# A change to a kernel

A Trainium2 kernel in raw Bass. Each change is traced through the code before it is run; then its result is given, and at the end why.

## The inputs

From the reference program:

~~~python
kernel_name = 'mk_vit_tower_d1_tok_img256_r4_9300f0'
~~~

The reference program's inputs, by name, type and shape:

~~~text
x: float32 [4, 1, 1024, 64]
L0_tok_d_gamma_batched: float32 [1024, 1024]
L0_tok_Wq: float32 [64, 64]
L0_tok_bq: float32 [64]
L0_tok_Wk: float32 [64, 64]
L0_tok_bk: float32 [64]
L0_tok_Wv: float32 [64, 64]
L0_tok_bv: float32 [64]
L0_tok_Wo: float32 [64, 64]
L0_tok_bo: float32 [64]
L0_tok_prelu_a: float32 []
L0_attn_Wx: float32 [64, 128]
L0_attn_bx: float32 [128]
L0_attn_Wbc: float32 [64, 256]
L0_attn_bbc: float32 [256]
L0_attn_Wd: float32 [64, 128]
L0_attn_bd: float32 [128]
L0_attn_Wy: float32 [128, 64]
L0_attn_by: float32 [64]
L0_ffn_gate_w: float32 [64, 16]
L0_ffn_gate_b: float32 [16]
L0_ffn_w1: float32 [16, 64, 128]
L0_ffn_w2: float32 [16, 64, 128]
L0_ffn_w3: float32 [16, 128, 64]
~~~

## The kernel

This version passes the check below. Parts that the changes do not touch are left out, as marked.

~~~python
from contextlib import ExitStack
import concourse.bass as bass
from concourse import mybir
F32 = mybir.dt.float32
BF16 = mybir.dt.bfloat16
I32 = mybir.dt.int32
ALU = mybir.AluOpType
ACT = mybir.ActivationFunctionType
AX_X = mybir.AxisListType.X
PE_ENGINE = mybir.EngineType.PE
SP_ENGINE = mybir.EngineType.SP
P = 128
NB, T, D = 4, 1024, 64
CH = 128
NE, HID = 16, 128
HALVES, UNITS = 2, 4
LAST = UNITS - 1
BH = NB // HALVES
CW = T // 2
JT = T // P
UT = BH * CW // P
TT = UT // BH
STEPS = JT
ALL_STEPS = UNITS * STEPS
DENSE_UNIT = 3
ROUTED_UNITS = (0, 1, 2)
PARTS = len(ROUTED_UNITS)
GB = 4
PAIRS = GB // 2
OWN = NE
OWN_GROUPS = OWN // GB
SHARED = 2 * UT
GROUPS = (OWN + SHARED) // GB
ROUTED = PARTS * GROUPS
def part_of(u):
    return ROUTED_UNITS.index(u)
def part_and_group(n):
    return divmod(n, GROUPS)
SHARED_NO = {n: i for i, n in enumerate(n for n in range(ROUTED) if part_and_group(n)[1] >= OWN_GROUPS)}
SHARED_AT = {i: n for n, i in SHARED_NO.items()}
DENSE = 2 * NE
ALL_GROUPS = ROUTED + DENSE
ALL_PAIRS = ALL_GROUPS // 2
EPS = 1e-5
LAST_TILES = 4
COMBINES = UT // LAST_TILES
D0, X0, B0, C0, SSMCOLS = 0, 128, 256, 384, 512
BK, BQ, BX, BB, BC, BD, PRELU, BO, BY, NVEC = 0, 1, 2, 3, 4, 5, 6, 7, 8, 9
NEG_A, NEG_BO, HALF_BD, NDER = 0, 1, 2, 3
VW, VB, VO, VCOLS = 0, 128, 256, 320
CG = P + 2 * NE
BEAT = {
    "relu": (1, 1), "sq1": (2, 2), "std1": (2, 4), "tanh_table": (6, 4), "turned": (4, 4), "tanh": (14, 6),
    "keep": (15, 11), "half": (21, 21), "sqrt_table": (14, 15), "sq2": (18, 18), "std2": (18, 18), "h": (20, 21),
    "center1": (2, 2), "turn": (5, 6), "d": (7, 7), "x": (8, 8), "b": (10, 12), "c": (12, 14), "out": (15, 16),
    "center2": (16, 17), "turn_h": (21, 19), "count": (24, 21), "owner_row": (28, 14), "prelu": (0, 0),
    "var1": (0, 3), "scale1": (5, 4), "xs": (9, 10), "bx": (11, 12), "scan0": (12, 14), "scan1": (12, 15),
    "read": (13, 15), "residual": (14, 15), "var2": (17, 18), "scale2": (18, 18), "rows2": (18, 1),
    "logits": (19, 18), "mark0": (19, 19), "one0": (22, 19), "mark1": (22, 20), "one1": (22, 21), "place": (26, 24),
    "slots": (26, 24), "spread": (26, 27), "owners": (31, 35), "weights": (24, 22), "dispatch": (4, 22),
}
ROUTING = ("count", "owner_row", "place", "slots", "spread", "owners")
DENSE_WORK = ("dispatch",)
MIX_LAG = 1
MIX_BUFS = 3
PV_LAG = 3
UB = 2 * STEPS
BEATS = UNITS * UB - 2 + PV_LAG + max(last for _, last in BEAT.values()) + 1
FIRST_PROJ_BEAT = 2
PROJ1_BEATS = {5: "V", 7: "K0", 8: "Q0", 9: "K1", 10: "Q1"}
GATE_W_BEAT = 12
SLOT_BUFS = 2
ACT_BUFS = 4
WEIGHTS_AFTER = (-2, -2, -2, -2, 1, 3, 3, 6, 7, 7, 8, 8)
GIVEN_PAIR = 6
FIRST_SPREAD = 8
X_PAIR = 4
FFN_BEAT = 62
FFN_RATES = (4, 4, 0, 1, 1, 0, 2, 1, 1, 0, 2, 0, 1, 0, 1, 0, 0, 0, 1, 2, 1, 2, 4, 0, 3, 0, 1)
POOL_ORDER = ("s0", "s1", "s2", "g0", "g1", "g2")
PIECES = 4
WEIGHT_BUFS = 8
RES_BUFS = 2
SPLIT = 3
LEAD = 2
DENSE_RUNS = (0, 0, 0, 32)
FIRST_TURN = 18
def items():
    order, e = [], 0
    for r, n in enumerate(DENSE_RUNS):
        order += [("dense", k) for k in range(e, e + n)]
        e += n
        if r < PARTS:
            order += [("routed", g) for g in range(r * GROUPS, (r + 1) * GROUPS)]
    return order
ITEMS = items()
ROUTED_POS = [ITEMS.index(("routed", g)) for g in range(ROUTED)]
DENSE_POS = [ITEMS.index(("dense", k)) for k in range(DENSE)]
COMBINE_AFTER = (11, 13, 15, 17, 21, 24)
WARM = 30
def unit_end(u):
    return UB * (u + 1) - 2 + PV_LAG
def due(name, m):
    units = ROUTED_UNITS if name in ROUTING else (DENSE_UNIT,) if name in DENSE_WORK else range(UNITS)
    return [u for u in units if m - unit_end(u) == BEAT[name][u == LAST]]
def scores_at(m):
    step = m // 2 if m % 4 == 2 else (m + 1) // 2
    return [step] if m % 4 in (2, 3) and 0 < step < ALL_STEPS else []
def pv_at(m):
    step = 2 * (m // 4 - 1) + m % 4
    return [step] if m % 4 < 2 and 0 <= step < ALL_STEPS else []
def piece_at(n):
    return n // PIECES - LEAD, n % PIECES
def expert_pieces_at(m):
    k = m - FFN_BEAT
    if not 0 <= k < len(FFN_RATES):
        return []
    first = sum(FFN_RATES[:k])
    return [piece_at(i) for i in range(first, first + FFN_RATES[k])]
def routed_pair(i):
    kind, g = ITEMS[2 * i] if 0 <= i < ALL_PAIRS else ("", 0)
    return g // 2 if kind == "routed" else None
END_AT = tuple(DENSE_POS[(c + 1) * NE - 1] // 2 + 1 for c in range(2))
TURN_AT = (max(END_AT[0] + 1, FIRST_TURN), END_AT[1])
ADD_AT = (TURN_AT[0] + 1, TURN_AT[1])
EARLY_PIECES = sum(len(expert_pieces_at(m)) for m in range(BEATS))
def out_order():
    order = []
    routed = [(u, m) for u in ROUTED_UNITS for m in range(COMBINES)]
    for n in range(ALL_PAIRS + 2):
        order += [part for part, at in zip(routed, COMBINE_AFTER) if at == n]
        if n in ADD_AT:
            order.append((DENSE_UNIT, ADD_AT.index(n)))
    return order
OUT_ORDER = out_order()
def build_layer(nc, xT, dgT, wqk, vecs, wssm, wgate, rows, wvo, wy, w12, w3, out):
    with ExitStack() as ctx:
        def sb(name, shape, dt=F32):
            return ctx.enter_context(nc.sbuf_tensor(name, shape, dt))
        def sem(name):
            return ctx.enter_context(nc.semaphore(name))
        slots_dram = [nc.dram_tensor(f"slots{r}", [GROUPS * GB * P, D], F32).ap() for r in range(PARTS)]
        results_dram = [nc.dram_tensor(f"results{r}", [GROUPS * GB * P, D], F32).ap() for r in range(PARTS)]
        xs = sb("xs", [P, HALVES, T])
        kq = sb("kq", [P, HALVES, 2, T])
        dg = sb("dg", [P, 2, JT, CW])
        v = sb("v", [P, HALVES, JT, BH, D])
        mixed = sb("mixed", [P, MIX_BUFS, BH, CW])
        hT = sb("hT", [P, 2, CW])
        squares = sb("squares", [P, UT, D])
        n1 = sb("n1", [P, UT, D])
        n2 = sb("n2", [P, 2, UT, D])
        nT = sb("nT", [P, CW])
        relu_neg = nT
        stats = sb("stats", [P, 2, 3, UT])
        tnh = sb("tnh", [P, BH, CW])
        keep = sb("keep", [P, BH, CW])
        drive = sb("drive", [P, BH, CW])
        read = tnh
        state = sb("state", [P, BH, 2, CW])
        h = sb("h", [P, UNITS, UT, D])
        wqk_sb = sb("wqk_sb", [P, 2 * P])
        wssm_sb = sb("wssm_sb", [P, SSMCOLS])
        wgate_sb = sb("wgate_sb", [P, 2 * NE])
        cg = sb("cg", [P, CG])
# ... lines 166 to 180 left out
        before = sb("before", [P, P], BF16)
# ... lines 182 to 186 left out
        zeros = sb("zeros", [P, 256])
        logits = sb("logits", [P, UT, NE])
        best = sb("best", [P, 2, UT])
        top = sb("top", [P, 2, UT, NE])
# ... lines 191 to 204 left out
        weight = sb("weight", [P, UNITS, UT, 2])
        slots = sb("slots", [P, SLOT_BUFS, 2 * GB, D])
        slots_t = sb("slots_t", [P, 2, 2 * PAIRS, P])
        silu = sb("silu", [P, 2, 2, PAIRS * P])
# ... lines 209 to 211 left out
        nT2 = sb("nT2", [P, CW])
        dispatch = sb("dispatch", [P, 2, UT, NE])
        pick = xs[:, 0, :].bitcast(BF16).rearrange("p (e m) -> p e m", e=NE)
        spare_xs = xs[:, 1, :].bitcast(BF16)
# ... lines 216 to 220 left out
        ring = ctx.enter_context(nc.psum_tensor("ring", [P, 4, CW], F32))
        acc = ctx.enter_context(nc.psum_tensor("acc", [P, CW], F32))
        side = ctx.enter_context(nc.psum_tensor("side", [P, 2, CW], F32))
        turn = ctx.enter_context(nc.psum_tensor("turn", [P, CW], F32))
# ... lines 225 to 249 left out
        slot_done, owner_done = sem("slot_done"), sem("owner_done")
        spread_done, owner_row = sem("spread_done"), sem("owner_row")
        diff_done, half_done = sem("diff_done"), sem("half_done")
        raw_taken, scale_done = sem("raw_taken"), sem("scale_done")
# ... lines 254 to 269 left out
        def unit_of(u):
            return u // 2, u % 2
        def load_of_dg(th, j):
            return ld_dg[4 * th + j // 2]
        def rows_b(b):
            return slice(b * D, (b + 1) * D)
        def slots_bank(i):
            return ring[:, i, :] if i < 2 else acc[:, :]
        result_bank = turn[:, :]
        sum_bank = side[:, 0, 0:CW // 2]
        x_bank = side[:, 0, :]
        given_bank = side[:, 1, :]
        def spread_bank(e):
            if e % 2 == 1:
                return side[:, 1, :]
            return side[:, 0, :] if e < NE // 2 else acc[:, :]
        def turned_sum(c):
            return side[:, 1, 0:GB * D]
        def cg_tiles():
            return side[:, :, 0:2 * CG].rearrange("p k (t c) -> p k t c", c=CG)
        def count_bank(u):
            return turn[:, 0:(UT + 1) * NE]
        def owner_bank(u):
            return turn[0:1, CW - SHARED:CW]
        def own_expert(block):
            return NE - 1 - block
        def hidden_banks(n):
            return ring[:, 2 * (n % 2):2 * (n % 2) + 2, :]
        def tiles(bank):
            return bank.rearrange("p (i d) -> p i d", d=D)
        KQ_ORDER = ("K0", "Q0", "K1", "Q1")
        def kq_bank(hh, name):
            if hh == 0:
                return side[:, 0 if name[0] == "K" else 1, :]
            return {"K0": turn[:, :], "Q0": side[:, 0, :], "K1": side[:, 1, :], "Q1": turn[:, :]}[name]
        def v_bank(hh, c):
            return (turn[:, :], acc[:, :])[c] if hh == 0 else side[:, c, :]
        def kq_part(hh, name):
            c = int(name[1])
            return kq[:, hh, 0 if name[0] == "K" else 1, c * CW:(c + 1) * CW]
        @block.sync
        def _(sp):
            def load_x(hh, c):
                sp.dma_start(xs[:, hh, c * CW:(c + 1) * CW],
                             xT[hh * BH:(hh + 1) * BH, :, c * CW:(c + 1) * CW].rearrange("b d t -> (b d) t")
                             ).then_inc(ld_x[hh][c], 16)
            def load_dg(th, jj):
                sp.dma_start(dg[:, th, 2 * jj:2 * jj + 2, :],
                             dgT[2 * jj * P:(2 * jj + 2) * P, th * CW:(th + 1) * CW]
                             .rearrange("(a p) t -> p a t", p=P)).then_inc(ld_dg[4 * th + jj], 16)
# ... lines 320 to 340 left out
            def load_slots(i):
                r, g = part_and_group(2 * i)
                if g == 0:
                    sp.wait_ge(scattered[r], 16 * 2 * UT)
                if i >= SLOT_BUFS:
                    sp.wait_ge(sturned, i - SLOT_BUFS + 1)
                sp.dma_start(slots[:, i % SLOT_BUFS, :, :],
                             slots_dram[r][g * GB * P:(g + 2) * GB * P, :]
                             .rearrange("(n p) c -> p n c", p=P)).then_inc(ld_slots[i % SLOT_BUFS], 16)
            def load_weights(k):
                r, g = part_and_group(SHARED_AT[k])
                if g == OWN_GROUPS:
                    sp.wait_ge(owner_done, r + 1)
                _, owner = nc.values_load_multi_w_load_instructions(
                    owner_i[0:1, k * GB:(k + 1) * GB], engines=[SP_ENGINE], min_val=0, max_val=NE - 1,
                    skip_runtime_bounds_check_because="the owner of a block is at most NE - 1")
                if k >= WEIGHT_BUFS:
                    sp.wait_ge(hid_done, ROUTED_POS[SHARED_AT[k - WEIGHT_BUFS]] + 1)
                for j in range(GB):
                    sp.dma_start(w12_shared[rows_b(j % 2), k % WEIGHT_BUFS, j // 2, :],
                                 w12[bass.ds(owner[j] * D, D), :]).then_inc(ld_shared[k % WEIGHT_BUFS], 16)
# ... lines 362 to 369 left out
            def out_tiles(u, i0, n_tiles, b):
                hh, c = unit_of(u)
                t0, nt = c * TT + i0 // BH, n_tiles // BH
                sp.dma_start(
                    out[hh * BH + b, t0 * P:(t0 + nt) * P, :].rearrange("(t p) d -> p t d", p=P),
                    h[:, u, i0:i0 + n_tiles, :].rearrange("p (t b) d -> p t b d", b=BH)[:, :, b, :]).then_inc(out_done, 16)
            done = 0
            for u, m in OUT_ORDER:
                if u == DENSE_UNIT:
                    sp.wait_ge(summed, m + 1)
                else:
                    done += 1
                    sp.wait_ge(combined, done)
# ... lines 383 to 386 left out
        def _(pool):
            n = [0]
            def link(ins):
                n[0] += 1
                ins.then_inc(consts_pool, 1)
                pool.wait_ge(consts_pool, n[0])
# ... lines 393 to 425 left out
            def scatter(u):
                r = part_of(u)
                pool.wait_ge(zeroed, 16 * PARTS)
                pool.wait_ge(norm_done[1], u + 1)
                pool.wait_ge(slot_done, r + 1)
                for i in range(UT):
                    for k in range(2):
                        pool.indirect_dma_start(
                            out=slots_dram[r], out_offset=bass.IndirectOffsetOnAxis(ap=slot_i[:, r, k, i:i + 1], axis=0),
                            in_=n2[:, u % 2, i, :], in_offset=None).then_inc(scattered[r], 16)
            def gather(u):
                r = part_of(u)
                for i in range(RES_BUFS):
                    pool.wait_ge(stored[i], 16 * ((r + 1) * GROUPS // 2 // RES_BUFS))
                for i in range(UT):
                    for k in range(2):
                        pool.indirect_dma_start(
                            out=back_v[:, r, i, k, :], out_offset=None, in_=results_dram[r],
                            in_offset=bass.IndirectOffsetOnAxis(ap=slot_i[:, r, k, i:i + 1], axis=0)
                        ).then_inc(gathered[r * COMBINES + i // LAST_TILES], 16)
            for name in POOL_ORDER:
                u = int(name[1])
                if name[0] == "s":
                    scatter(u)
                else:
                    gather(u)
        @block.scalar
        def _(s):
            def take_kq(hh, name):
                n = 4 * hh + KQ_ORDER.index(name)
                s.wait_ge(kq_proj, n + 1)
                col = BK if name[0] == "K" else BQ
                s.activation(kq_part(hh, name), kq_bank(hh, name), ACT.Identity, bias=vec[:, col:col + 1]).then_inc(kq_done, 1)
            def relus(u):
                s.wait_ge(pv_done, (u + 1) * STEPS)
                if u >= 1:
                    s.wait_ge(c_done, u)
                if u >= 2:
                    s.wait_ge(h2_done, u - 1)
                s.activation(hT[:, u % 2, :], acc[:, :], ACT.Relu, bias=vec[:, BO:BO + 1]).then_inc(relu_done, 1)
                s.activation(relu_neg[:, :], acc[:, :], ACT.Relu, scale=-1.0, bias=der[:, NEG_BO:NEG_BO + 1]).then_inc(relu_done, 1)
            def norm_squares(which, u):
# ... lines 468 to 474 left out
                rows_ = (turn[:, :], n2[:, u % 2].rearrange("p i d -> p (i d)"))[which]
                if u == LAST:
                    s.activation(squares[:, :, :].rearrange("p i d -> p (i d)"), rows_, ACT.Square).then_inc(squared[which], 1)
                    return
                for i in range(UT):
                    last = s.activation(squares[:, i, :], rows_[:, i * D:(i + 1) * D], ACT.Square, accum_out=stats[:, which, 0, i:i + 1])
                last.then_inc(var_done[which], 1)
            def take_raw(u):
                s.wait_ge(cen_done[1], u + 1)
                if u >= 2:
                    s.wait_ge(scattered[part_of(u - 2)], 16 * 2 * UT)
                s.activation(n2[:, u % 2].rearrange("p (k t b) d -> p k t (b d)", k=2, b=BH), cg_tiles()[:, :, :, 0:P],
                             ACT.Copy).then_inc(raw_taken, 1)
            def norm_std(which, u):
                s.wait_ge(var_done[which], u + 1)
                s.activation(stats[:, which, 1, :], stats[:, which, 0, :], ACT.Sqrt, scale=1.0 / D,
                             bias=eps[:, 0:1]).then_inc(std_done[which], 1)
            def scale_rows(u):
                s.wait_ge(scale_done, u + 1)
                s.wait_ge(raw_taken, u + 1)
                for i in range(UT):
                    last = s.activation(n2[:, u % 2, i, :], n2[:, u % 2, i, :], ACT.Copy, scale=stats[:, 1, 2, i:i + 1])
                last.then_inc(norm_done[1], 1)
            def load_table(u, n, func):
                s.activation(spare[:, 4 * u + n:4 * u + n + 1], eps[:, :], func)
            def take_turned(u):
                s.wait_ge(turned, u + 1)
                s.activation(nT[:, :], turn[:, :], ACT.Copy).then_inc(nT_done, 1)
            def take_d(u):
                s.wait_ge(d_done, u + 1)
                if u >= 1:
                    s.wait_ge(wy_done, u)
                    s.wait_ge(scan_done, 2 * u)
                s.activation(tnh[:, :, :], side[:, :, :], ACT.Tanh, scale=0.5, bias=der[:, HALF_BD:HALF_BD + 1]).then_inc(tanh_done, 1)
                s.wait_ge(tanh_done, u + 1)
                s.activation(drive[:, :, :], tnh[:, :, :], ACT.Copy, scale=0.5, bias=0.5).then_inc(sig_done, 1)
            def take_keep(u):
                s.activation(keep[:, :, :], tnh[:, :, :], ACT.Copy, scale=-0.5, bias=0.5).then_inc(keep_done, 1)
            def take_h(u):
                s.wait_ge(h2_done, u + 1)
                s.activation(h[:, u].rearrange("p i d -> p (i d)"), side[:, 1, :], ACT.Copy).then_inc(h_done, 1)
            def take_x(u):
                s.wait_ge(x_turned, 1)
                s.activation(nT2[:, :], x_bank, ACT.Copy).then_inc(nT2_done, 1)
            def take_given():
                s.wait_ge(given_turned, 1)
                s.activation(given_t[:, :], given_bank, ACT.Copy).then_inc(given_done, 1)
            def take_sum(c):
                s.wait_ge(res_done, DENSE_POS[(c + 1) * NE - 1] + 1)
                s.activation(sum_t[:, c, :], sum_bank, ACT.Copy).then_inc(sum_done, 1)
            def half_tanhs(u):
                s.wait_ge(diff_done, u + 1)
                s.activation(half_tanh[:, u], diff[:, u], ACT.Tanh, scale=0.5).then_inc(half_done, 1)
            def take_slots(i):
                s.wait_ge(sturned, i + 1)
                if i >= 2:
                    s.wait_ge(hid_done, ROUTED_POS[2 * (i - 2) + 1] + 1)
                s.activation(slots_t[:, i % 2].rearrange("p n c -> p (n c)"), slots_bank(i), ACT.Copy).then_inc(sin_done, 1)
            def silus(n):
                s.wait_ge(hid_done, n + 1)
                if n >= 2:
                    s.wait_ge(act_done, n - 1)
                s.activation(silu[:, n % 2], hidden_banks(n)[:, :, 0:PAIRS * P], ACT.Silu).then_inc(silu_done, 1)
            def take_result(i):
                s.wait_ge(res_done, ROUTED_POS[2 * i + 1] + 1)
                if i >= RES_BUFS:
                    s.wait_ge(stored[i % RES_BUFS], 16 * (i // RES_BUFS))
                s.activation(res[:, i % RES_BUFS].rearrange("p n d -> p (n d)"), result_bank, ACT.Copy).then_inc(res_read, 1)
                r, g = part_and_group(2 * i)
                s.wait_ge(res_read, i + 1)
                s.dma_start(results_dram[r][g * GB * P:(g + 2) * GB * P, :]
                            .rearrange("(n p) d -> p n d", p=P), res[:, i % RES_BUFS]).then_inc(stored[i % RES_BUFS], 16)
            def expert_piece(i, piece):
                if piece == 0 and routed_pair(i + 1) is not None:
                    take_slots(routed_pair(i + 1))
                if piece in (1, 2) and 0 <= i < ALL_PAIRS:
                    silus(2 * i + piece - 1)
                if piece == 1 and i == X_PAIR:
                    take_x(DENSE_UNIT)
                if piece == 1 and i == GIVEN_PAIR:
                    take_given()
                if piece == 3:
                    if routed_pair(i - 1) is not None:
                        take_result(routed_pair(i - 1))
                    if i in END_AT:
                        take_sum(END_AT.index(i))
# ... lines 561 to 569 left out
            for m in range(BEATS):
# ... lines 571 to 587 left out
                for u in due("rows2", m):
                    if u < LAST:
                        scale_rows(u)
                for u in due("tanh_table", m):
# ... lines 592 to 607 left out
        def _(pe):
            def warm_up(n):
                for i in range(n):
                    pe.matmul(ring[:, 0, 0:P], ones[:, :], ones[:, :], start=True, stop=True)
            def project_kq(hh, name):
# ... lines 613 to 615 left out
                if hh == 0 and c == 1:
                    pe.wait_ge(kq_done, 1 if name == "K1" else 2)
                if hh == 1 and name == "K0":
                    pe.wait_ge(v_done, 1)
# ... lines 620 to 623 left out
                pe.wait_ge(ld_x[hh][c], 16)
                w0 = 0 if name[0] == "K" else P
                pe.matmul(kq_bank(hh, name), wqk_sb[:, w0:w0 + P], xs[:, hh, c * CW:(c + 1) * CW],
                          start=True, stop=True).then_inc(kq_proj, 1)
            def project_v(hh, c):
                pe.wait_ge(wv_done, 2 if c == 0 else 3)
                if hh == 1:
                    pe.wait_ge(kq_done, 4)
                pe.wait_ge(ld_x[hh][c], 16)
                for j in range(JT // 2):
                    x0 = c * CW + j * P
                    mm = pe.matmul(v_bank(hh, c)[:, j * P:(j + 1) * P], xs[:, hh, x0:x0 + P], wv[:, :], start=True, stop=True)
                mm.then_inc(v_proj, 1)
# ... lines 637 to 666 left out
            def center1(u):
                pe.wait_ge(prelu_done, u + 1)
                if u == 0:
                    pe.wait_ge(kq_done, 8)
                else:
                    pe.wait_ge(nT_done, u)
                if u >= 2:
# ... lines 674 to 679 left out
            def turn_norm(u):
                pe.wait_ge(norm_done[0], u + 1)
                rows_ = n1[:, :, :].rearrange("p (t b) d -> p t (b d)", b=BH)
                for t in range(TT):
                    mm = pe.transpose(turn[:, t * P:(t + 1) * P], rows_[:, t, :], ident[:, :])
                mm.then_inc(turned, 1)
            def product(col, done):
                for b in range(BH):
                    mm = pe.matmul(side[:, b, :], wssm_sb[rows_b(b), col:col + CH], nT[rows_b(b), :], start=True, stop=True)
                mm.then_inc(done, 1)
            def product_d(u):
                pe.wait_ge(nT_done, u + 1)
                if u == 0:
                    pe.wait_ge(ld_small, 64)
                    pe.wait_ge(kq_done, 8)
                    pe.wait_ge(gate_w_done, 1)
                else:
                    pe.wait_ge(logits_done, u)
                    pe.wait_ge(h_done, u)
                product(D0, d_done)
            def product_x(u):
                pe.wait_ge(tanh_done, u + 1)
                product(X0, x_done)
            def product_b(u):
                pe.wait_ge(xs_done, u + 1)
                product(B0, b_done)
            def product_c(u):
                pe.wait_ge(bx_done, u + 1)
                product(C0, c_done)
            def ssm_out(u):
                pe.wait_ge(read_done, u + 1)
                for b in range(BH):
                    mm = pe.matmul(side[rows_b(b), 0, :], wy_sb[:, :], read[:, b, :], start=True, stop=True)
                mm.then_inc(wy_done, 1)
            def center2(u):
                pe.wait_ge(hT2_done, u + 1)
                for t in range(TT):
                    mm = pe.matmul(side[:, t // 2, t % 2 * CG:(t % 2 + 1) * CG], hT[:, u % 2, t * P:(t + 1) * P], cg[:, :],
                                   start=True, stop=True)
                mm.then_inc(cen_done[1], 1)
            def turn_h(u):
                pe.wait_ge(raw_taken, u + 1)
                pe.wait_ge(logits_done, u + 1)
                for t in range(TT):
                    mm = pe.transpose(side[:, 1, t * P:(t + 1) * P], hT[:, u % 2, t * P:(t + 1) * P], ident[:, :])
                mm.then_inc(h2_done, 1)
            def count(u):
                r = part_of(u)
                pe.wait_ge(chosen_done, r + 1)
# ... lines 729 to 741 left out
            def owner_rows(u):
                r = part_of(u)
                pe.wait_ge(spread_done, r + 1)
                pe.wait_ge(count_read, r + 1)
                if r == PARTS - 1:
                    pe.wait_ge(*turn_free[0])
                    turn_free[0] = (owner_done, PARTS)
                pe.matmul(owner_bank(u), owner_col[0:SHARED, :], ident[0:SHARED, 0:SHARED],
                          start=True, stop=True).then_inc(owner_row, 1)
            owner = {}
            turn_free = [(nT_done, UNITS)]
            def turn_slots(i):
                if i == 0:
                    pe.wait_ge(mixed_done, ALL_STEPS - 1)
                if i == 2:
                    pe.wait_ge(relu_done, 2 * UNITS)
                pe.wait_ge(ld_slots[i % SLOT_BUFS], 16 * (i // SLOT_BUFS + 1))
                if i >= 3:
                    pe.wait_ge(sin_done, i)
                for q in range(2 * PAIRS):
                    mm = pe.transpose(slots_bank(i)[:, q * P:(q + 1) * P],
                                      slots[:, i % SLOT_BUFS, 2 * q:2 * q + 2, :].rearrange("p n d -> p (n d)"), ident[:, :])
                mm.then_inc(sturned, 1)
            def turn_x(u):
                pe.wait_ge(norm_done[1], u + 1)
                pe.wait_ge(logits_done, u + 1)
                rows_ = n2[:, u % 2].rearrange("p (t b) d -> p t (b d)", b=BH)
                for t in range(TT):
                    mm = pe.transpose(x_bank[:, t * P:(t + 1) * P], rows_[:, t, :], ident[:, :])
                mm.then_inc(x_turned, 1)
            def hidden(p, q):
# ... lines 773 to 790 left out
                for part in range(2):
                    c = (part * PAIRS + q) * P
                    for b in range(2):
                        if g < OWN_GROUPS:
                            w = w12_sb[rows_b(b), own_expert(g * GB + 2 * q + b)]
                        else:
                            w = w12_shared[rows_b(b), k % WEIGHT_BUFS, q]
                        mm = pe.matmul(hidden_banks(p)[:, b, c:c + P], w[:, part * HID:(part + 1) * HID],
# ... lines 799 to 801 left out
            def result(p):
# ... lines 803 to 810 left out
                for k in range(GB):
                    e = own_expert(g * GB + k) if g < OWN_GROUPS else owner[n][k]
                    w = w3_sb[:, e * D:(e + 1) * D] if g < OWN_GROUPS else w3_sb[:, bass.ds(e * D, D)]
                    mm = pe.matmul(result_bank[:, (n % 2 * GB + k) * D:(n % 2 * GB + k + 1) * D], act[:, p % ACT_BUFS, k % 2, k // 2 * P:(k // 2 + 1) * P],
                                   w, start=True, stop=True)
                mm.then_inc(res_done, 1)
            def turn_given():
                pe.wait_ge(dispatch_done, 1)
                pe.wait_ge(h_done, UNITS)
                pe.wait_ge(pick_done, 1)
                for t in range(TT):
                    mm = pe.matmul(given_bank[:, t * P:(t + 1) * P], pieces[:, t].rearrange("p b c -> p (b c)"), ident_b[:, :],
                                   start=True, stop=True)
                mm.then_inc(given_turned, 1)
            def spread_gate(e):
                pe.wait_ge(given_done, 1)
                pe.wait_ge(nT2_done, 1)
                if e >= 2:
                    pe.wait_ge(weighed_done, e - 1)
                if e == NE // 2:
                    pe.wait_ge(sin_done, ROUTED // 2)
                pe.matmul(spread_bank(e), pick[:, e, :], given_t[:, :], start=True, stop=True).then_inc(spread_out, 1)
            def hidden_dense(p):
                c, e = divmod(ITEMS[p][1], NE)
                if c == 0:
                    pe.wait_ge(weighed_done, e + 1)
                pe.wait_ge(act_done, p - 1)
                cols = slice(c * PAIRS * P, (c + 1) * PAIRS * P)
                for part in range(2):
                    for b in range(BH):
                        x = weighed[rows_b(b), e, cols] if part else nT2[rows_b(b), cols]
                        mm = pe.matmul(hidden_banks(p)[:, b, part * PAIRS * P:(part + 1) * PAIRS * P],
                                       w12_sb[rows_b(b), e, part * HID:(part + 1) * HID], x, start=True, stop=True)
                mm.then_inc(hid_done, 1)
            def result_dense(p):
                c, e = divmod(ITEMS[p][1], NE)
                if c == 0 and e == 0:
                    pe.wait_ge(weighed_done, NE // 2)
                if c == 1 and e == 0:
                    pe.wait_ge(sum_done, 1)
                pe.wait_ge(act_done, p + 1)
                for b in range(BH):
                    mm = pe.matmul(sum_bank[rows_b(b), :], w3_sb[:, e * D:(e + 1) * D], act[:, p % ACT_BUFS, b, :],
                                   start=e == 0, stop=e == NE - 1)
                mm.then_inc(res_done, 1)
            def turn_sum(c):
                pe.wait_ge(sum_done, c + 1)
                if c == 1:
                    pe.wait_ge(summed, 1)
                for t in range(PAIRS):
                    mm = pe.transpose(turned_sum(c)[:, t * P:(t + 1) * P], sum_t[:, c, t * P:(t + 1) * P], ident[:, :])
                mm.then_inc(sum_turned, 1)
            def expert_piece(i, piece):
                if piece in (0, 1) and 0 <= i < ALL_PAIRS:
                    p = 2 * i + piece
                    if ITEMS[p][0] == "routed":
                        for q in range(PAIRS):
                            hidden(p, q)
                    else:
                        hidden_dense(p)
                if piece == 0 and i == X_PAIR:
                    turn_x(DENSE_UNIT)
                if piece == 0 and i == GIVEN_PAIR:
                    turn_given()
                if piece in (0, 1) and 0 <= 2 * (i - FIRST_SPREAD) < NE:
                    spread_gate(2 * (i - FIRST_SPREAD) + piece)
                if piece == 2 and 1 <= i <= ALL_PAIRS:
                    for p in (2 * i - 2, 2 * i - 1):
                        (result if ITEMS[p][0] == "routed" else result_dense)(p)
                if piece == 3:
                    if routed_pair(i + 2) is not None:
                        turn_slots(routed_pair(i + 2))
                    if i in TURN_AT:
                        turn_sum(TURN_AT.index(i))
# ... lines 885 to 893 left out
            for m in range(BEATS):
# ... lines 895 to 903 left out
                if m in PROJ1_BEATS:
                    if PROJ1_BEATS[m] == "V":
                        project_v(1, 0)
                        project_v(1, 1)
                    else:
                        project_kq(1, PROJ1_BEATS[m])
                if m == GATE_W_BEAT:
                    pe.wait_ge(ld_small, 64)
                    pe.wait_ge(kq_done, 6)
                    pe.matmul(side[:, 0, 0:2 * NE], center_m[:, :], wgate_sb[:, :], start=True, stop=True).then_inc(cg_done, 1)
                for u in due("count", m):
                    count(u)
                for u in due("owner_row", m):
                    owner_rows(u)
                for u in due("center2", m):
                    center2(u)
                for u in due("turn_h", m):
                    turn_h(u)
                for u in due("center1", m):
                    center1(u)
# ... lines 924 to 940 left out
        def _(dve):
            steps = [0]
            def link(ins):
                steps[0] += 1
                ins.then_inc(dve_step, 1)
                dve.wait_ge(dve_step, steps[0])
            def row_of(r, n):
                return r[:, :].unsqueeze(1).broadcast_to([P, n, r.shape[1]])
            def take_v(hh, c):
                dve.wait_ge(v_proj, 2 * hh + c + 1)
                dve.tensor_tensor(v[:, hh, c * JT // 2:(c + 1) * JT // 2].rearrange("p j b d -> p (j b) d"),
                                  tiles(v_bank(hh, c)), row_of(row_v, JT), ALU.add).then_inc(v_done, 1)
            def mix(step):
                u, j = divmod(step, STEPS)
                if u < 2 and j % 2 == 0:
                    dve.wait_ge(load_of_dg(u, j), 16)
                dve.wait_ge(scores_done, step + 1)
                if step >= MIX_BUFS:
                    dve.wait_ge(pv_done, step - MIX_BUFS + 1)
                r = 2 * (step % 2)
                dve.tensor_tensor(mixed[:, step % MIX_BUFS], ring[:, r:r + 2, :],
                                  dg[:, u % 2, j, :].unsqueeze(1).broadcast_to([P, BH, CW]), ALU.mult).then_inc(mixed_done, 1)
            def prelu(u):
                dve.wait_ge(relu_done, 2 * u + 2)
                dve.scalar_tensor_tensor(out=hT[:, u % 2, :], in0=relu_neg[:, :], scalar=der[:, NEG_A:NEG_A + 1],
                                         in1=hT[:, u % 2, :], op0=ALU.mult, op1=ALU.add).then_inc(prelu_done, 1)
            def norm_var(which, u):
                dve.wait_ge(squared[which], 1)
                dve.tensor_reduce(stats[:, which, 0, :], squares[:, :, :], AX_X, ALU.add).then_inc(var_done[which], 1)
            def norm_scale(which, u):
                dve.wait_ge(std_done[which], u + 1)
                if which == 1:
                    if u >= 1:
                        dve.wait_ge(norm_done[1], u)
                    dve.reciprocal(stats[:, 1, 2, :], stats[:, 1, 1, :]).then_inc(scale_done, 1)
                    if u == LAST:
                        dve.wait_ge(scale_done, u + 1)
                        dve.wait_ge(raw_taken, u + 1)
# ... lines 979 to 986 left out
            def ssm_xs(u):
                dve.wait_ge(x_done, u + 1)
                dve.wait_ge(sig_done, u + 1)
                dve.scalar_tensor_tensor(out=drive[:, :, :], in0=side[:, :, :], scalar=vec[:, BX:BX + 1], in1=drive[:, :, :],
                                         op0=ALU.add, op1=ALU.mult).then_inc(xs_done, 1)
            def ssm_bx(u):
                dve.wait_ge(b_done, u + 1)
                dve.wait_ge(xs_done, u + 1)
                dve.scalar_tensor_tensor(out=drive[:, :, :], in0=side[:, :, :], scalar=vec[:, BB:BB + 1], in1=drive[:, :, :],
                                         op0=ALU.add, op1=ALU.mult).then_inc(bx_done, 1)
            def ssm_scan(u, b):
                dve.wait_ge(bx_done, u + 1)
                dve.wait_ge(keep_done, u + 1)
                if u >= 2:
                    dve.wait_ge(read_done, u - 1)
                start = 0.0 if u % 2 == 0 else state[:, b, 0, CW - 1:CW]
                dve.tensor_tensor_scan(state[:, b, u % 2, :], keep[:, b, :], drive[:, b, :], start,
                                       ALU.mult, ALU.add).then_inc(scan_done, 1)
            def ssm_read(u):
                dve.wait_ge(c_done, u + 1)
                dve.wait_ge(scan_done, 2 * u + 2)
                dve.scalar_tensor_tensor(out=read[:, :, :], in0=side[:, :, :], scalar=vec[:, BC:BC + 1],
                                         in1=state[:, :, u % 2, :], op0=ALU.add, op1=ALU.mult).then_inc(read_done, 1)
            def residual(u):
                dve.wait_ge(wy_done, u + 1)
                dve.scalar_tensor_tensor(out=hT[:, u % 2, :], in0=side[:, 0, :], scalar=vec[:, BY:BY + 1], in1=hT[:, u % 2, :],
                                         op0=ALU.add, op1=ALU.add).then_inc(hT2_done, 1)
            def take_logits(u):
                dve.wait_ge(cen_done[1], u + 1)
                dve.wait_ge(scale_done, u + 1)
                for k in range(2):
                    i = slice(k * UT // 2, (k + 1) * UT // 2)
                    raw = cg_tiles()[:, k, :, P:CG].rearrange("p t (b e) -> p t b e", b=BH)
                    scale = stats[:, 1, 2, i].rearrange("p (t b) -> p t b", b=BH).unsqueeze(3).broadcast_to([P, UT // 4, BH, NE])
                    link(dve.tensor_tensor(logits[:, i, :].rearrange("p (t b) e -> p t b e", b=BH), raw, scale, ALU.mult))
                dve.tensor_tensor(logits[:, :, :], logits[:, :, :], row_of(row, UT), ALU.add).then_inc(logits_done, 1)
            full = [P, UT, NE]
            def choose_marks(u, k):
                if k == 0:
                    dve.wait_ge(logits_done, u + 1)
                link(dve.tensor_reduce(best[:, k], logits[:, :, :], AX_X, ALU.max))
                link(dve.tensor_tensor(mark[:, :, :], logits[:, :, :], best[:, k].unsqueeze(2).broadcast_to(full), ALU.is_equal))
                link(dve.tensor_tensor(mark[:, :, :], mark[:, :, :], rank_of[:, :].unsqueeze(1).broadcast_to(full), ALU.mult))
            def choose_one(u, k):
                link(dve.tensor_reduce(r_b[:, k], mark[:, :, :], AX_X, ALU.max))
                link(dve.tensor_tensor(top[:, k], mark[:, :, :], r_b[:, k].unsqueeze(2).broadcast_to(full), ALU.is_equal))
                if k == 0:
                    link(dve.scalar_tensor_tensor(out=logits[:, :, :], in0=top[:, 0], scalar=-3e38, in1=logits[:, :, :],
                                                  op0=ALU.mult, op1=ALU.add))
                    return
                if u != DENSE_UNIT:
                    if part_of(u) >= 1:
                        dve.wait_ge(count_done, part_of(u))
                    dve.tensor_tensor(chosen[:, 0:UT, :], top[:, 0], top[:, 1], ALU.add).then_inc(chosen_done, 1)
                dve.tensor_tensor(diff[:, u], best[:, 0], best[:, 1], ALU.subtract).then_inc(diff_done, 1)
            def place(u):
                n = UT * NE
                dve.wait_ge(count_done, part_of(u) + 1)
                ranks = count_bank(u)[:, 0:n].rearrange("p (i e) -> p i e", e=NE)
                link(dve.tensor_scalar(n_int[:, :], count_bank(u)[:, n:n + NE], 1.0, float(P - 1), ALU.max, ALU.add))
                link(dve.tensor_scalar(n_int[:, :], n_int[:, :], -P, None, ALU.bitwise_and))
                link(dve.tensor_tensor_scan(first_slot[:, 1:NE], ones16[:, 1:NE], n_int[:, 0:NE - 1], 0.0, ALU.mult, ALU.add))
                link(dve.scalar_tensor_tensor(out=slot[:, :, :], in0=ranks, scalar=float(P),
                                              in1=first_slot[:, :].unsqueeze(1).broadcast_to(full), op0=ALU.is_ge, op1=ALU.mult))
                dve.scalar_tensor_tensor(out=slot[:, :, :], in0=ranks, scalar=-float(P), in1=slot[:, :, :],
                                         op0=ALU.add, op1=ALU.add).then_inc(count_read, 1)
            def give_slots(u):
                r = part_of(u)
                dve.wait_ge(count_read, r + 1)
                link(dve.tensor_tensor(found[:, :, :, :], top[:, :, :, :],
                                       slot[:, :, :].unsqueeze(1).broadcast_to([P, 2, UT, NE]), ALU.mult))
                link(dve.tensor_reduce(slot_f[:, :, :], found[:, :, :, :], AX_X, ALU.add))
                dve.scalar_tensor_tensor(out=slot_i[:, r], in0=r_b[:, :, :], scalar=float(P), in1=slot_f[:, :, :],
                                         op0=ALU.mult, op1=ALU.add).then_inc(slot_done, 1)
            def spread(u):
                r = part_of(u)
                link(dve.tensor_tensor(is_past[:, :], first_slot[0:SHARED, :], block_at[:, :], ALU.is_le))
                if r >= 1:
                    dve.wait_ge(owner_row, r)
                dve.tensor_reduce(owner_col[:, :], is_past[:, :], AX_X, ALU.add).then_inc(spread_done, 1)
            def owners(u):
                r = part_of(u)
                dve.wait_ge(owner_row, r + 1)
                of_part = owner_i[:, r * SHARED:(r + 1) * SHARED]
                link(dve.tensor_scalar(of_part, owner_bank(u), -1.0, None, ALU.add))
                dve.tensor_scalar(of_part, of_part, NE - 1, None, ALU.bitwise_and).then_inc(owner_done, 1)
            def weights(u):
                dve.wait_ge(half_done, u + 1)
                for k in range(2):
                    link(dve.tensor_scalar(weight[:, u, :, k], half_tanh[:, u], 0.5 - k, 0.5, ALU.mult, ALU.add))
            def gated(n):
                dve.wait_ge(silu_done, n + 1)
                if n >= ACT_BUFS:
                    dve.wait_ge(res_done, n - ACT_BUFS + 1)
                dve.tensor_tensor(act[:, n % ACT_BUFS], hidden_banks(n)[:, :, PAIRS * P:2 * PAIRS * P], silu[:, n % 2],
                                  ALU.mult).then_inc(act_done, 1)
            def dispatches(u):
                for k in range(2):
                    link(dve.tensor_tensor(dispatch[:, k], top[:, k], weight[:, u, :, k].unsqueeze(2).broadcast_to(full), ALU.mult))
                link(dve.tensor_tensor(dispatch[:, 0], dispatch[:, 0], dispatch[:, 1], ALU.add))
                dve.wait_ge(pieces_zeroed, 1)
                rest, left = (dispatch[:, k].rearrange("p (t b) e -> p t b e", b=BH) for k in range(2))
                high, mid, low = (pieces[:, :, :, n:SPLIT * NE:SPLIT] for n in range(SPLIT))
                link(dve.tensor_copy(high, rest))
                link(dve.tensor_tensor(left, rest, high, ALU.subtract))
                link(dve.tensor_copy(mid, left))
                dve.tensor_tensor(low, left, mid, ALU.subtract).then_inc(dispatch_done, 1)
            def weigh(e):
                dve.wait_ge(spread_out, e + 1)
                dve.wait_ge(mixed_done, ALL_STEPS)
                dve.wait_ge(nT2_done, 1)
                dve.tensor_tensor(weighed[:, e, :], spread_bank(e), nT2[:, :], ALU.mult).then_inc(weighed_done, 1)
            def add_sum(c):
                i = slice(c * GB, (c + 1) * GB)
                dve.wait_ge(sum_turned, c + 1)
                dve.wait_ge(h_done, DENSE_UNIT + 1)
                dve.tensor_tensor(h[:, DENSE_UNIT, i], h[:, DENSE_UNIT, i], tiles(turned_sum(c)), ALU.add).then_inc(summed, 1)
            def expert_piece(i, piece):
                if piece in (0, 1) and 0 <= 2 * (i - FIRST_SPREAD) < NE:
                    weigh(2 * (i - FIRST_SPREAD) + piece)
                if piece in (2, 3) and 0 <= i < ALL_PAIRS:
                    gated(2 * i + piece - 2)
                if piece == 1:
                    for c, at in enumerate(COMBINE_AFTER):
                        if at == i:
                            combine(*divmod(c, COMBINES))
                if piece == 3 and i in ADD_AT:
                    add_sum(ADD_AT.index(i))
            def combine(r, m):
                u = ROUTED_UNITS[r]
                i = slice(m * LAST_TILES, (m + 1) * LAST_TILES)
                dve.wait_ge(gathered[r * COMBINES + m], 16 * 2 * LAST_TILES)
                dve.wait_ge(h_done, u + 1)
                got = back_v[:, r, i]
                link(dve.tensor_tensor(got, got, weight[:, u, i, :].unsqueeze(3).broadcast_to([P, LAST_TILES, 2, D]), ALU.mult))
                link(dve.tensor_tensor(h[:, u, i], h[:, u, i], got[:, :, 0, :], ALU.add))
                dve.tensor_tensor(h[:, u, i], h[:, u, i], got[:, :, 1, :], ALU.add).then_inc(combined, 1)
            dve.wait_ge(ld_vec, 16)
            link(dve.tensor_scalar(der[:, NEG_A:NEG_BO + 1], vec[:, PRELU:BO + 1], -1.0, None, ALU.mult))
            dve.tensor_scalar(der[:, HALF_BD:HALF_BD + 1], vec[:, BD:BD + 1], 0.5, None, ALU.mult).then_inc(der_done, 1)
            dve.wait_ge(der_done, 1)
            dve.wait_ge(wvo_done, 1)
            dve.wait_ge(consts_pool, 3)
            dve.tensor_copy(wv[0:D, 0:D], acc[0:D, 0:D]).then_inc(wv_done, 1)
            dve.tensor_copy(wv[D:P, D:P], acc[D:P, 0:D]).then_inc(wv_done, 1)
            dve.tensor_copy(row_v[:, :], acc[:, D:2 * D]).then_inc(wv_done, 1)
            dve.wait_ge(wv_done, 3)
            take_v(0, 0)
            dve.wait_ge(consts, 1)
            for m in range(BEATS):
                if m >= MIX_LAG and (m - MIX_LAG) % 2 == 0 and m - MIX_LAG < 2 * ALL_STEPS:
                    mix((m - MIX_LAG) // 2)
                if m == FIRST_PROJ_BEAT:
                    take_v(0, 1)
                if m in PROJ1_BEATS and PROJ1_BEATS[m] == "V":
                    take_v(1, 0)
                    take_v(1, 1)
                if m == GATE_W_BEAT:
                    dve.wait_ge(cg_done, 1)
                    dve.tensor_copy(gate_w[:, :], side[:, 0, 0:2 * NE]).then_inc(gate_w_done, 1)
                for u in due("place", m):
                    place(u)
                for u in due("slots", m):
                    give_slots(u)
                for u in due("spread", m):
                    spread(u)
                for u in due("owners", m):
                    owners(u)
                for u in due("weights", m):
                    weights(u)
                for u in due("dispatch", m):
                    dispatches(u)
                if LAST in due("var2", m):
                    norm_var(1, LAST)
                for u in due("scale2", m):
                    norm_scale(1, u)
                for u in due("logits", m):
                    take_logits(u)
                for k in range(2):
                    for u in due(f"mark{k}", m):
                        choose_marks(u, k)
                    for u in due(f"one{k}", m):
                        choose_one(u, k)
                for u in due("prelu", m):
                    prelu(u)
                if LAST in due("var1", m):
                    norm_var(0, LAST)
                for u in due("scale1", m):
                    norm_scale(0, u)
                for u in due("xs", m):
                    ssm_xs(u)
                for u in due("bx", m):
                    ssm_bx(u)
                for b in range(BH):
                    for u in due(f"scan{b}", m):
                        ssm_scan(u, b)
                for u in due("read", m):
                    ssm_read(u)
                for u in due("residual", m):
                    residual(u)
                for n, piece in expert_pieces_at(m):
                    expert_piece(n, piece)
            for piece_no in range(EARLY_PIECES, (LEAD + ALL_PAIRS + 2) * PIECES):
                expert_piece(*piece_at(piece_no))
def kernel(**inputs):
    import numpy as np
    import concourse.bacc as bacc
    from concourse.bass_utils import run_bass_kernel_spmd as run
    def a(name):
        return np.asarray(inputs[name])
    def both(m):
        return np.concatenate([m, m], axis=0)
    def diagonal(m):
        z = np.zeros_like(m)
        return np.concatenate([np.concatenate([m, z], axis=1), np.concatenate([z, m], axis=1)], axis=0)
    wbc, bbc = a("L0_attn_Wbc"), a("L0_attn_bbc")
    n = wbc.shape[1] // 2
    wqk = np.concatenate([diagonal(a("L0_tok_Wk")), diagonal(a("L0_tok_Wq"))], axis=1)
    wssm = both(np.concatenate([a("L0_attn_Wd"), a("L0_attn_Wx"), wbc[:, :n], wbc[:, n:]], axis=1))
    vecs = np.stack([both(a("L0_tok_bk")), both(a("L0_tok_bq")), a("L0_attn_bx"), bbc[:n], bbc[n:], a("L0_attn_bd"),
                     np.broadcast_to(a("L0_tok_prelu_a"), (P,)), both(a("L0_tok_bo")), both(a("L0_attn_by"))], axis=1)
    wv_t = a("L0_tok_Wv").T
    wvo = np.concatenate([wv_t, wv_t, np.broadcast_to(a("L0_tok_bv")[:, None], (D, P)), a("L0_tok_Wo")], axis=1)
    w12 = np.concatenate([a("L0_ffn_w1"), a("L0_ffn_w2")], axis=2).reshape(NE * D, 2 * HID)
    arrays = {
        "xT": a("x").reshape(NB, T, D).transpose(0, 2, 1),
        "dgT": a("L0_tok_d_gamma_batched").T,
        "wqk": wqk, "vecs": vecs, "wssm": wssm, "wgate": diagonal(a("L0_ffn_gate_w")),
        "rows": np.broadcast_to(a("L0_ffn_gate_b"), (P, NE)),
        "wvo": wvo, "wy": a("L0_attn_Wy"), "w12": w12,
        "w3": a("L0_ffn_w3").transpose(1, 0, 2).reshape(HID, -1),
    }
    arrays = {k: np.ascontiguousarray(m) for k, m in arrays.items()}
    nc = bacc.Bacc("TRN2", target_bir_lowering=False, num_devices=1)
    args = [nc.dram_tensor(k, m.shape, mybir.dt.from_np(m.dtype), kind="ExternalInput").ap() for k, m in arrays.items()]
    out = nc.dram_tensor("out", (NB, T, D), F32, kind="ExternalOutput").ap()
    build_layer(nc, *args, out)
    r = run(nc, [arrays], core_ids=[0])
    return r.results[0]["out"]
~~~

## The check

Each version is built for the chip and then run in the instruction-level simulator with its race detector on. The run must end, and the outputs must be finite and agree with the reference within bounds. A version can fail by a data race, a semaphore race, a deadlock, NaN or inf, wrong values, a read of memory that it has not written, or a refusal by the build. The simulator fills memory that was never written with NaN and refuses most reads of bytes that still belong to an earlier tile. The race detector takes semaphore waits and drains, with what follows from them, as order. Queue order serves between TensorE's matmuls and transposes, except in the row-tile case below; on another engine it does not order a compute instruction's write after an earlier compute instruction's read, whatever the distance. It also counts as data races, when nothing orders them, two engines on one PSUM bank and 32-partition quadrant, reads included; two matmuls from different row tiles of one tiling mode into one bank and quadrant; and two Pool instructions in which different Q7 cores both read or both write the same 16 partitions, the cores being counted from each operand's start partition. A wait on an engine's compute instruction covers its earlier compute instructions. Most reads of SBUF or PSUM bytes last written under another tensor's name are refused, padding included.

## Change 1, to the kernel above

~~~diff
--- before.py
+++ after.py
@@ -53,11 +53,11 @@
     "relu": (1, 1), "sq1": (2, 2), "std1": (2, 4), "tanh_table": (6, 4), "turned": (4, 4), "tanh": (14, 6),
     "keep": (15, 11), "half": (21, 21), "sqrt_table": (14, 15), "sq2": (18, 18), "std2": (18, 18), "h": (20, 21),
     "center1": (2, 2), "turn": (5, 6), "d": (7, 7), "x": (8, 8), "b": (10, 12), "c": (12, 14), "out": (15, 16),
-    "center2": (16, 17), "turn_h": (21, 19), "count": (24, 21), "owner_row": (28, 14), "prelu": (0, 0),
+    "center2": (16, 17), "turn_h": (21, 19), "count": (24, 24), "owner_row": (30, 28), "prelu": (0, 0),
     "var1": (0, 3), "scale1": (5, 4), "xs": (9, 10), "bx": (11, 12), "scan0": (12, 14), "scan1": (12, 15),
     "read": (13, 15), "residual": (14, 15), "var2": (17, 18), "scale2": (18, 18), "rows2": (18, 1),
-    "logits": (19, 18), "mark0": (19, 19), "one0": (22, 19), "mark1": (22, 20), "one1": (22, 21), "place": (26, 24),
-    "slots": (26, 24), "spread": (26, 27), "owners": (31, 35), "weights": (24, 22), "dispatch": (4, 22),
+    "logits": (19, 18), "mark0": (19, 19), "one0": (22, 19), "mark1": (22, 20), "one1": (22, 21), "place": (27, 26),
+    "slots": (28, 26), "spread": (28, 26), "owners": (33, 31), "weights": (24, 22), "dispatch": (4, 22),
 }
 ROUTING = ("count", "owner_row", "place", "slots", "spread", "owners")
 DENSE_WORK = ("dispatch",)
@@ -102,7 +102,8 @@
     return UB * (u + 1) - 2 + PV_LAG
 def due(name, m):
     units = ROUTED_UNITS if name in ROUTING else (DENSE_UNIT,) if name in DENSE_WORK else range(UNITS)
-    return [u for u in units if m - unit_end(u) == BEAT[name][u == LAST]]
+    last = ROUTED_UNITS[-1] if name in ROUTING else LAST
+    return [u for u in units if m - unit_end(u) == BEAT[name][u == last]]
 def scores_at(m):
     step = m // 2 if m % 4 == 2 else (m + 1) // 2
     return [step] if m % 4 in (2, 3) and 0 < step < ALL_STEPS else []
@@ -1144,14 +1145,6 @@
                 if m == GATE_W_BEAT:
                     dve.wait_ge(cg_done, 1)
                     dve.tensor_copy(gate_w[:, :], side[:, 0, 0:2 * NE]).then_inc(gate_w_done, 1)
-                for u in due("place", m):
-                    place(u)
-                for u in due("slots", m):
-                    give_slots(u)
-                for u in due("spread", m):
-                    spread(u)
-                for u in due("owners", m):
-                    owners(u)
                 for u in due("weights", m):
                     weights(u)
                 for u in due("dispatch", m):
@@ -1184,6 +1177,14 @@
                     ssm_read(u)
                 for u in due("residual", m):
                     residual(u)
+                for u in due("place", m):
+                    place(u)
+                for u in due("slots", m):
+                    give_slots(u)
+                for u in due("spread", m):
+                    spread(u)
+                for u in due("owners", m):
+                    owners(u)
                 for n, piece in expert_pieces_at(m):
                     expert_piece(n, piece)
             for piece_no in range(EARLY_PIECES, (LEAD + ALL_PAIRS + 2) * PIECES):
~~~

### Trace

**Step 1. Hunks.**
- `BEAT`: changes the beats of `count`, `owner_row`, `place`, `slots`, `spread` and `owners`. These touch the `turn` bank, `slot`, `first_slot`, `owner_col`, `owner_i`, and `count_read`, `slot_done`, `spread_done`, `owner_row`, `owner_done`.
- `due`: for routing work the second entry now applies to unit 2; previously no routed unit equalled `LAST`.
- DVE loop: the four routing calls leave the place before `weights`.
- DVE loop: they return after `residual`, before the expert pieces.

**Step 2. Beats.** `unit_end(u)` is 16u+17: 17, 33, 49, 65.
- `count`: 41, 57, 73, as before.
- `place`: 44, 60, 75 (was 43, 59, 75).
- `slots` and `spread`: 45, 61, 75 (was 43, 59, 75).
- `owner_row`: 47, 63, 77 (was 45, 61, 77).
- `owners`: 50, 66, 80 (was 48, 64, 80).

`BEATS` falls from 101 to 64-2+3+31+1 = 97. The last FFN beat is 88 and `dispatch` for unit 3 is beat 87, so nothing listed is dropped.

**Step 3. Are the marks overwritten before `give_slots` reads them?** `top` and `r_b` are rewritten by `choose_one(u+1, 0)` at beats 55, 71 and 84. `give_slots` runs at 45, 61 and 75, each earlier on DVE, and its reading instructions pass through `link` or precede many linked ones. The rewrite also follows `link` waits, which cover earlier DVE instructions. No fault here.

**Step 4. Does a later `slot_done` stall the Pool chain?** `take_raw(2)` waits for `scattered[0]`, which needs `slot_done` 1 from beat 45; `center2(2)` is at beat 65. `take_raw(3)` needs part 1, from beat 61, against `center2(3)` at 82. `turn_slots(0)` on PE at beat 62 needs only part 0. These waits look backwards, with room.

**Step 5. Units 0 and 1 on `turn`.** `owner_rows(0)` at PE beat 47 waits for `spread_done` 1 and `count_read` 1 from DVE beats 45 and 44. `owners(0)` at DVE 50 waits for `owner_row` 1 from PE 47. The next `turn` user is `center1(2)` at PE 51. For unit 1 the same places are 61, 63, 66 and 67. DVE runs `residual(1)` at 47 and `residual(2)` at 63, whose `wy_done` comes from `out` beats 48 and 64. PE reaches those with only DVE work up to beats 46 and 62 behind it. Some waits of `center1` and `count` are left out; no cycle follows from the printed ones.

**Step 6. Unit 2, beat 75.** DVE now runs `ssm_xs(3)` (65+10) before `place(2)`. It needs `x_done` 4 from PE beat 73, the beat of `count(2)`. PE reaches `owner_rows(2)` only at 77. The new order closes without a loop.

**Step 7. Unit 2, beat 80: what now stands before `owners(2)`?** For unit 3, offset 15 is due for `scan1`, `read` and `residual`. The moved block puts all three first. `residual(3)` begins with `dve.wait_ge(wy_done, u + 1)`, that is `wy_done >= 4`. The fourth increment is in `ssm_out(3)`, and `"out": (15, 16)` puts that at 65+16 = beat 81 on PE. So `owners(2)` is held until PE has passed beat 80.

**Step 8. Does PE need `owner_done` 3 before beat 81?** Rates up to beat 79 sum to 18, and `FFN_RATES[18]` is 1, so beat 80 issues piece 18: `piece_at(18)` = (2, 2). On PE, piece 2 with i=2 calls `result` for p=2 and p=3. `result` writes `result_bank = turn[:, :]`. The previous user of that bank is `owner_rows(2)` at beat 77, which sets `turn_free[0] = (owner_done, PARTS)`. The opening of `result` is left out, but this record hands a wait to the next `turn` user, and that user is this `result`. It must wait, since DVE `owners(2)` still reads `owner_bank(u)` in the same bank and quadrant; the PSUM page of the Trainium skill makes any two engines there a collision.

**Step 9. The cycle.** PE at beat 80 waits for `owner_done >= 3`. DVE increments that in `owners(2)`, queued behind `residual(3)`. `residual(3)` waits for `wy_done >= 4`, which PE emits at beat 81, behind the waiting `result`. Before the change, `owners(2)` stood ahead of `residual(3)` in beat 80, needing only `owner_row` 3 from PE 77, so the loop was open. The PE loop's calls for `out` and the pieces are among lines left out; the shared beat tables place them.

**Step 10. Weighing.** Timing cannot break this loop, because both queues issue in program order. If the unseen opening of `result` did not use `turn_free`, a bank conflict with `owners(2)` would take its place. The wait is the far likelier reading. Forecast: PE and DVE stop on each other at beat 80.

Verdict before the run: it deadlocks (chance of passing: 6 in 100).

### Result

The version deadlocked.

~~~text
DeadlockException: Deadlock detected!
simulate(): machine quiescent with 9 timeline(s) still parked — deadlock:
  Core 0: PE waits for DVE, DVE waits for PE.
  Core 0: PE is stuck at I-2038 (EventSemaphore, just before kernel.py:815): owner_done (Sem175) is 2 and must be >= 3. DVE I-3608 (TensorScalarPtr, kernel.py:1073) would add 1, but comes 2 instructions after I-3604, where DVE is stuck.
  Core 0: DVE is stuck at I-3604 (TensorScalarPtr, kernel.py:1013): wy_done (Sem166) is 3 and must be >= 4. PE I-2050 (Matmult, kernel.py:713) would add 1, but comes 10 instructions after I-2038, where PE is stuck.
  Core 0: SP is stuck at I-350 (DMACopy, kernel.py:348): sturned (Sem187) is 4 and must be >= 5. PE I-2056 (Matmult, kernel.py:763) would add 1, but comes 15 instructions after I-2038, where PE is stuck; 7 more instructions would add to it.
  Core 0: PL is stuck at I-788 (EventSemaphore, just before kernel.py:443): stored0 (Sem194) is 16 and must be >= 32. ACT I-1206 (DMACopy, kernel.py:546) would add 16, but comes 17 instructions after I-1181, where ACT is stuck; 4 more instructions would add to it.
  Core 0: ACT is stuck at I-1181 (Activation, kernel.py:543): res_done (Sem192) is 2 and must be >= 4. PE I-2042 (Matmult, kernel.py:815) would add 1, but comes 4 instructions after I-2038, where PE is stuck; 53 more instructions would add to it.
~~~

## Trying a fix

Steps 7 to 9 found it: PE I-2038 needs `owner_done` 3 from DVE I-3608, behind I-3604, which needs `wy_done` 4 from PE I-2050. `owners(2)` must precede `residual(3)`; beat 79 supplies that and leaves the moved block in place.

~~~diff
--- before.py
+++ after.py
@@ -58,5 +58,5 @@
     "read": (13, 15), "residual": (14, 15), "var2": (17, 18), "scale2": (18, 18), "rows2": (18, 1),
     "logits": (19, 18), "mark0": (19, 19), "one0": (22, 19), "mark1": (22, 20), "one1": (22, 21), "place": (27, 26),
-    "slots": (28, 26), "spread": (28, 26), "owners": (33, 31), "weights": (24, 22), "dispatch": (4, 22),
+    "slots": (28, 26), "spread": (28, 26), "owners": (33, 30), "weights": (24, 22), "dispatch": (4, 22),
 }
 ROUTING = ("count", "owner_row", "place", "slots", "spread", "owners")
~~~

`owners(2)` runs at 49+30 = beat 79, after `scan0` of unit 3 and before beat 80's `residual(3)`. It needs only `owner_row` 3 from PE beat 77. No expert piece falls at 79, so its place in the DVE queue matches the passing kernel. `BEATS` falls to 96, still past beat 88. The remaining risk is a hidden fault in the moved work of units 0 and 1, where some waits are left out; that seems small. Chance of passing: 90 in 100.

The patched version passed the check.

The run confirms that `owners(2)` at beat 79 removes the cycle, and that the moved work of units 0 and 1 passes the check; the patched version was not run on a chip. It cures the fault with no added wait. It gives up one value of the change, 31 for unit 2, while the block stays after `residual`. Nothing shows that beat 79 is the only beat that would do.

## Why change 1 failed

The rule is that each engine's queue goes on only in its own order, so an increment behind a held wait cannot help another engine reach the increment that frees that wait. In the first kernel the `owners` loop stood ahead of `residual` within beat 80, which kept the same waits harmless. By the Trainium skill's page on debugging hangs, unsatisfiable semaphore waits are a usual cause of a kernel hang, so the kernel would be expected to hang on a chip too (not run).

The trace in hindsight. Steps 7 to 9 decided it and hold. The rates recount to 18 through beat 79, and the message's `res_done` of 2 fits one earlier pair of results.

Step 8 inferred the wait of `result` from `turn_free`, since its opening is left out; step 9 inferred the place of the PE calls from the beat tables. The message bears out both, and it settles step 10's alternative of a bank conflict: the wait exists. The patched version, which changes only the beat of `owners(2)`, shows that the rest of the moved block could stay where the change put it.

To carry over. When a block is moved later within one engine's loop body, list the waits that now stand ahead of its increments, and check by beat whether the engine meant to satisfy them first waits, directly or through another engine, for one of those increments.
